# A change to a kernel

A Trainium2 kernel in raw Bass. Each change is traced through the code before it is run; then its result is given, and at the end why.

## The inputs

From the reference program:

~~~python
kernel_name = 'mk_early_fusion_embed_d1_tok_img768_r4_b86a06'
~~~

The reference program's inputs, by name, type and shape:

~~~text
x: float32 [8, 3, 112, 112]
x_txt: int32 [8, 512]
L0_tok_W_proj: float32 [192, 768]
L0_tok_b_proj: float32 [192]
L0_tok_gamma: float32 [192]
L0_tok_beta: float32 [192]
L0_txt_emb: float32 [8000, 192]
L0_txt_Wq: float32 [4, 192, 192]
L0_txt_bq: float32 [4, 192]
L0_txt_Wk: float32 [4, 192, 192]
L0_txt_bk: float32 [4, 192]
L0_txt_Wv: float32 [4, 192, 192]
L0_txt_bv: float32 [4, 192]
L0_txt_Wo: float32 [4, 192, 192]
L0_txt_bo: float32 [4, 192]
L0_txt_g1: float32 [4, 192]
L0_txt_bn1: float32 [4, 192]
L0_txt_W1: float32 [4, 192, 768]
L0_txt_bw1: float32 [4, 768]
L0_txt_W2: float32 [4, 768, 192]
L0_txt_bw2: float32 [4, 192]
L0_txt_g2: float32 [4, 192]
L0_txt_bn2: float32 [4, 192]
L0_attn_W_qkv: float32 [2304, 192]
L0_attn_scale: float32 [12]
L0_attn_W_out: float32 [192, 768]
L0_attn_b_out: float32 [192]
L0_ffn_gate_w: float32 [192, 8]
L0_ffn_w_up: float32 [8, 192, 768]
L0_ffn_b_up: float32 [8, 768]
L0_ffn_w_down: float32 [8, 768, 192]
L0_ffn_b_down: float32 [8, 192]
~~~

## The kernel

This version passes the check below. Parts that the changes do not touch are left out, as marked.

~~~python
import numpy as np
import concourse.bass as bass
from concourse import mybir
from contextlib import ExitStack
F32 = mybir.dt.float32
F32R = mybir.dt.float32r
BF16 = mybir.dt.bfloat16
I32 = mybir.dt.int32
U32 = mybir.dt.uint32
ALU = mybir.AluOpType
ACT = mybir.ActivationFunctionType
AX = mybir.AxisListType.X
B, IMG, TXT, D = 8, 49, 512, 192
N = IMG + TXT
P = 128
KC = 96
EPS = 1e-5
LAYERS, H1, DK = 4, 12, 16
FF = 768
H2, DH = 12, 64
EXPERTS = 8
VOCAB = 8000
BIG = 987654321.0
BASE = 16
# ... lines 25 to 29 left out
def embed_phase(nc, dram, tokens):
    TILES = B * TXT // P
# ... lines 32 to 34 left out
        sb = lambda n, s, d=F32: ctx.enter_context(nc.sbuf_tensor(n, s, d))
        sem = lambda n: ctx.enter_context(nc.semaphore(n))
        ids = sb("ids", [P, TILES], I32)
# ... lines 38 to 44 left out
        rows = sb("tok_rows", [P, 3, D])
# ... lines 46 to 54 left out
        ids_in, loaded, gathered, mm, dve, pool, stored = (
            sem(n) for n in ("ids_in", "tok_loaded", "gathered", "tok_mm", "tok_dve", "tok_pool", "tok_stored"))
        tick = sem("tok_tick")
        block = ctx.enter_context(nc.Block())
# ... lines 59 to 75 left out
        def _(g):
            g.wait_ge(dve, 4)
            for i in range(TILES):
                g.indirect_dma_start(words[:, i, :], None, dram["emb"],
                                     bass.IndirectOffsetOnAxis(ap=idu[:, i:i + 1], axis=0)).then_inc(gathered, 16)
            g.wait_ge(dve, 4 + 3 * IT)
            nc.gpsimd.memset(half[:, :], -0.5).then_inc(pool, 1)
            g.wait_ge(pool, 1)
            rsqrt_steps(nc, g, tick, rstd[0:98, :], mv[0:98, :, 1], var_eps[0:98, :], half[0:98, :], pool, 2)
            g.wait_ge(gathered, 16 * TILES)
            g.wait_ge(loaded, 64)
            for i in range(4):
                v = words[:, :, :].rearrange("p (b i) d -> p i b d", i=4)[:, i, :, :]
                nc.gpsimd.tensor_tensor(v, v, pos[:, i:i + 1, :].to_broadcast([P, B, D]), ALU.add).then_inc(pool, 1)
        @block.tensor
        def _(pe):
            pe.wait_ge(loaded, 64)
            for i in range(IT):
                for k in range(KT):
                    last = nc.tensor.matmul(ps[i][0:98, 0:D], patches[:, k, 98 * i:98 * i + 98], wproj[:, k, :],
                                            start=(k == 0), stop=(k == KT - 1))
                last.then_inc(mm, 1)
# ... lines 98 to 123 left out
RING = 3
def spread(main, side):
    out, done = [], 0
    for i, step in enumerate(main):
        out.append(step)
        due = len(side) * (i + 1) // len(main)
        out, done = out + side[done:due], due
    return out
class Counts:
    def __init__(self, steps, jobs, on_act, on_dve, start=None, first_job=0):
        self.steps, self.on_dve, self.first_job = steps, on_dve, first_job
        number = lambda kinds: {s: n for n, s in enumerate(x for x in steps if x[0] in kinds)}
        self.jobs = number(jobs)
# ... lines 137 to 142 left out
    def value(self, turn, name, step, turns_back=0):
        fixed = self.start[name] + self.tables[name][step] + 1 - turns_back * self.total(name)
        return turn * self.total(name) + fixed if self.looped else fixed
    looped = False
    def buffer(self, step):
        return (self.jobs[step] + self.first_job) % RING
    def freed(self, turn, step):
        j, order = self.jobs[step], list(self.jobs)
        if j < RING and not self.looped:
            return None
        before = order[j - RING]
        name = "dve" if before[0] in self.on_dve else "act"
        return name, self.value(turn, name, before, turns_back=1 if j < RING else 0)
class Region:
    def __init__(self, stage, past, steps, base, turn0, free, looped=False):
        self.stage, self.names, added = stage, stage.names, stage.added
        self.steps, self.turn0, self.looped, self.base, self.skip = steps, turn0, looped, base, len(past)
        every = self.every = past + steps
        self.where, self.sums = {}, {n: [0] for n in self.names}
        for i, step in enumerate(every):
# ... lines 163 to 165 left out
        free, used, opened, self.buffer, self.before = list(free), {}, {}, {}, {}
        self.free_at_start = None
        for i, step in enumerate(every):
# ... lines 169 to 185 left out
    def reached(self, it, name, i):
        fixed = self.base[name] + self.sums[name][i + 1] - self.sums[name][self.skip]
        return it * self.total(name) + fixed if self.looped else fixed
    def done(self, it, name, step, now):
        before = [i for i in self.where.get(step, []) if i < now + self.skip]
        return self.reached(it, name, before[-1]) if before else None
    def freed(self, it, now):
        i = self.before.get(now)
        if i is None:
            return None
        name = "dve" if self.every[i][0] in self.stage.on_dve else "act"
        return name, self.reached(it, name, i)
# ... lines 198 to 200 left out
ON_DVE = ("qk", "v", "max", "nt", "wo", "ft", "f2")
PARTS = {"v": 2, "wo": 2, "f1": 2, "f2": 4}
GROUP = 2
def half_steps(s, without=""):
# ... lines 205 to 215 left out
        step = next(left[k])
# ... lines 217 to 228 left out
    return step[0] not in PARTS or step[-1] == PARTS[step[0]] - 1
def first_part(step):
    return step[0] not in PARTS or step[-1] == 0
# ... lines 232 to 236 left out
def added(name, step):
    kind = step[0]
    if name == "pool":
        if kind == "split":
            return 4 if step[1] == "both" else 2
        return {"tx": 3, "wo": 2, "f2": 2, "res": 1, "ln": 3 if kind == "ln" and step[2] == 1 else 2}.get(kind, 0) * last_part(step)
    if name == "ln":
        return {"nt": 1, "wo": 8, "f2": 8, "ln": 4}.get(kind, 0) * last_part(step)
    return int(kind in {"mm": JOBS + ("pv",), "act": ON_ACT, "dve": ON_DVE}[name] and last_part(step))
class Encoder:
    names, on_dve = ("mm", "act", "dve", "ln", "pool"), ON_DVE
    added = staticmethod(added)
    @staticmethod
    def job(step):
        return None if step[0] not in JOBS else step[:-1] if step[0] in PARTS else step
    closes = staticmethod(last_part)
def encoder_phase(nc, dram, tokens):
# ... lines 254 to 264 left out
    with ExitStack() as ctx:
        sb = lambda n, s, d=F32: ctx.enter_context(nc.sbuf_tensor(n, s, d))
        sem = lambda n: ctx.enter_context(nc.semaphore(n))
        two = lambda n, s, d=F32: [sb(f"{n}{i}", s, d) for i in range(2)]
        ident = sb("ident", [P, P])
        raw = {"wqk": sb("wqk", [P, 2, 2 * D]), "w1": sb("w1", [P, 2, FF])}
        wqk, w1 = ([sb(f"{n}_{part}", raw[n].shape, F32R) for part in ("hi", "lo")] for n in ("wqk", "w1"))
# ... lines 272 to 277 left out
        rows = sb("enc_rows", [P, 6, D])
        h_in = two("h_in", [P, 4, D])
# ... lines 280 to 307 left out
        ring = [ctx.enter_context(nc.psum_tensor(f"ring{i}", [P, 2, 512], F32)) for i in range(RING)]
        acc = [ctx.enter_context(nc.psum_tensor(f"acc{i}", [P, 512], F32)) for i in range(2)]
        qk_dram = [nc.dram_tensor(f"qk_scratch{s}", [2, 2 * D, TXT], F32, kind="Internal").ap() for s in range(2)]
        fixed_in, mm, act, dve, ln, pool = (sem(n) for n in ("fixed_in", "mm", "act", "dve", "ln", "pool"))
# ... lines 312 to 314 left out
        h_loaded, res_in, spilled, max_in, stored = ([sem(f"{n}{s}") for s in range(2)] for n in
                                                     ("h_loaded", "res_in", "spilled", "max_in", "stored"))
        stacked = [[sem(f"stacked{s}_{g}") for g in range(3)] for s in range(2)]
        ones_set, tick = sem("ones_set"), sem("tick")
        h_dram = tokens[0:B * N, :].rearrange("(b n) d -> b n d", n=N)[:, IMG:N, :].rearrange(
            "b (i p) d -> b p i d", p=P)
        sems = {"mm": mm, "act": act, "dve": dve, "ln": ln, "pool": pool}
# ... lines 322 to 328 left out
        block = ctx.enter_context(nc.Block())
# ... lines 330 to 522 left out
                def link(ins):
                    at[0] += 1
                    ins.then_inc(ln, 1)
                    v.wait_ge(ln, ln_value())
# ... lines 527 to 719 left out
            def store(R, it, s, batch, now):
                await_step(sp, R, it, "pool", ("ln", s, 2), now)
                sp.sem_inc(tick, 1)
                sp.dma_start(h_dram[batch], h_out[:, :, :]).then_inc(stored[s], 16)
# ... lines 724 to 821 left out
TILES = [(i, min(P, N - P * i)) for i in range((N + P - 1) // P)]
# ... lines 823 to 829 left out
def batch_steps(without=""):
# ... lines 831 to 844 left out
    steps = [(k, next(left[k])) for k in A_ORDER]
    ahead = lambda x: x[0] in ("t", "ln") or x in (("lse", 0), ("maxt", 0)) or (
        x[0] in ("max", "sum") and x[1] < GH) or (x[0] == "qk" and x[2] < GH)
# ... lines 848 to 854 left out
class Attention:
    names, on_dve = ("mm", "act", "dve", "pool"), ("qk", "v", "maxt", "wo")
    on_pe = ("t", "qk", "v", "max", "maxt", "exp", "wo")
    @staticmethod
    def job(step):
        return ("max",) + step[1:] if step[0] == "sum" else step if step[0] in Attention.on_pe else None
    @staticmethod
    def closes(step):
        return step[0] != "max"
    @staticmethod
    def added(name, step):
        kind = step[0]
        if name == "pool":
            return int(kind == "exp" and step[1] % 2 == 1)
        if name == "act" and kind == "qk":
            return 2
        return int(kind in {"mm": Attention.on_pe + ("pv",), "act": ("t", "sum", "lse", "maxt", "exp"),
                            "dve": ("qk", "v", "max", "lse", "maxt", "take", "wo")}[name])
def flat(buf):
    return buf[:, :, :].rearrange("p a b -> p (a b)")[:, 512 - 2 * P:1024]
# ... lines 875 to 881 stand in the diff
    R_SECOND = Region(Attention, A_AHEAD + A_FIRST, A_BODY, R_FIRST.end(), 1, range(RING))
    R_LOOP = Region(Attention, A_BODY, A_BODY, R_SECOND.end(), 2, R_SECOND.free_at_start, looped=True)
# ... lines 884 to 888 left out
    with ExitStack() as ctx:
        sb = lambda n, s, d=F32: ctx.enter_context(nc.sbuf_tensor(n, s, d))
        sem = lambda n: ctx.enter_context(nc.semaphore("a_" + n))
        ident = sb("a_ident", [P, P])
# ... lines 893 to 901 left out
        xT = xT_and_shift[0:KC, :, :]
# ... lines 903 to 919 left out
        ring = [ctx.enter_context(nc.psum_tensor(f"a_ring{i}", [P, 2, 512], F32)) for i in range(RING)]
        acc = ctx.enter_context(nc.psum_tensor("a_acc", [P, 2, 512], F32))
        fixed_in, ready, loaded, loaded_again, mm, act, dve, ln, pool, stored = (sem(n) for n in (
# ... lines 923 to 929 stand in the diff
        def await_step(engine, R, it, name, step, now):
            value = R.done(it, name, step, now)
            if value is not None:
                engine.wait_ge(sems[name], value)
        def next_batch(R, h):
            return 1 if h < GH else 0
        block = ctx.enter_context(nc.Block())
        @block.sync
        def _(sp):
# ... lines 939 to 983 left out
            for dst, src in ((ident[:, :], dram["ident"]), (wqk[:, :, :], dram["a_wqk"]), (wv[:, :, :], dram["a_wv"]),
                             (wo[:, :, :], dram["a_wo"]), (b_out[:, :, :], dram["a_bout"].partition_broadcast(P)),
                             (scales[:, :], dram["a_scale"].partition_broadcast(P))):
                sp.dma_start(dst, src).then_inc(fixed_in, 16)
# ... lines 988 to 991 left out
            with sp.Fori(0, LOOPS) as it:
                steps(R_LOOP, it)
# ... lines 994 to 999 stand in the diff
                sp.wait_ge(placed[p], 48 * B)
        @block.gpsimd
# ... lines 1002 to 1126 left out
        def _(sc):
            def steps(R, it):
                for now, step in enumerate(R.steps):
# ... lines 1130 to 1157 left out
                    elif kind == "maxt":
                        g = step[1]
                        if g or R is not R_AHEAD:
                            sc.wait_ge(max_in[(g - 1) % GROUPS], per_batch(R, it, 32, 32))
                        nc.scalar.activation(shift_hi, flat(buf)[0:GH, 0:N], ACT.Copy).then_inc(act, 1)
                    elif kind == "exp":
                        h, i = step[1:]
                        r = TILES[i][1]
                        if h % 2 == 0:
# ... lines 1167 to 1172 stand in the diff
                steps(R, 0)
            with sc.Fori(0, LOOPS) as it:
# ... lines 1175 to 1261 left out
            for R in (R_FINAL, R_CLOSE):
                steps(R, 0)
# ... lines 1264 to 1273 stand in the diff
    assert turns * GT == T_ALL
    with ExitStack() as ctx:
        sb = lambda n, s, d=F32: ctx.enter_context(nc.sbuf_tensor(n, s, d))
# ... lines 1277 to 1283 stand in the diff
        logits = sb("r_logits", [P, GT, EXPERTS])
        stats = sb("r_stats", [P, GT, 6])
        mv = sb("r_mv", [P, GT, 2])
        rstd = sb("r_rstd", [P, GT])
        var_eps = sb("r_var_eps", [P, GT])
# ... lines 1289 to 1305 stand in the diff
                sp.dma_start(h[:, :, :], rows(fused, it)).then_inc(loaded, 16)
                sp.wait_ge(ln, it * (3 * GT) + (BASE + 3 * GT))
                sp.dma_start(rows(normed, it), xn[:, :, :]).then_inc(kept, 16)
# ... lines 1309 to 1315 stand in the diff
            with g.Fori(0, turns) as it:
                g.wait_ge(ln, it * (3 * GT) + (BASE + 2 * GT))
                rsqrt_steps(nc, g, tick, rstd[:, :], mv[:, :, 1], var_eps[:, :], half[:, :], rst, it * 2 + 1)
        @block.tensor
        def _(pe):
            pe.wait_ge(fixed_in, 32)
            with pe.Fori(0, turns) as it:
# ... lines 1323 to 1328 left out
                pe.wait_ge(xt_done, it + (BASE + 1))
                pe.wait_ge(lg_done, it + BASE)
                for i in range(GT):
                    for c in range(2):
                        last = nc.tensor.matmul(ps_g[:, EXPERTS * i:EXPERTS * i + EXPERTS], xT[:, c, P * i:P * i + P],
                                                gate_w[:, c, :], start=(c == 0), stop=(c == 1))
# ... lines 1335 to 1349 stand in the diff
                v.wait_ge(loaded, it * 16 + 16)
                for i in range(GT):
                    nc.vector.bn_stats(stats[:, i, :], h[:, i, :]).then_inc(ln, 1)
                v.wait_ge(ln, it * (3 * GT) + (BASE + GT))
# ... lines 1354 to 1356 left out
                v.wait_ge(rst, it * 2 + 2)
                v.wait_ge(kept, it * 32 + BASE)
                for i in range(GT):
                    nc.vector.tensor_scalar(xn[:, i, :], h[:, i, :], mv[:, i, 0:1], rstd[:, i:i + 1],
# ... lines 1361 to 1367 stand in the diff
        sem = lambda n: ctx.enter_context(nc.semaphore("p_" + n))
        logits = sb("p_logits", [P, T, E])
# ... lines 1370 to 1373 left out
        over = sb("p_over", [P, T, E, E])
# ... lines 1375 to 1378 left out
        before = sb("p_before", [P, P])
        ones = sb("p_ones", [P, P])
        run = [sb(f"p_run{k}", [P, T, E]) for k in range(2)]
        place = sb("p_place", [P, T, E])
        prod = [sb(f"p_prod{k}", [P, T, E]) for k in range(2)]
        slot_f = sb("p_slot_f", [P, 2, T])
        levels = sb("p_levels", [P, MOST])
        numbers = sb("p_numbers", [P, NBLOCKS])
        lane = sb("p_lane", [P, 1])
# ... lines 1388 to 1390 left out
        cum = sb("p_cum", [P, E, E])
        ends = sb("p_ends", [P, E])
# ... lines 1393 to 1404 stand in the diff
        def _(v):
            at = [0]
            def link(ins, name=None):
                at[0] += 1
                ins.then_inc(done, 1)
                v.wait_ge(done, at[0])
                if name:
                    progress[name] = at[0]
            tt = nc.vector.tensor_tensor
# ... lines 1414 to 1420 stand in the diff
            v.wait_ge(exp_done, 1)
            link(nc.vector.tensor_reduce(total[:, :], ex[:, :, :], AX, ALU.add))
            link(nc.vector.reciprocal(total[:, :], total[:, :]))
            link(tt(pr[:, :, :], ex[:, :, :], per_tile(total), ALU.mult))
            for e in range(E):
                mine = lambda n: pr[:, :, e:e + 1].to_broadcast([P, T, n])
                if e:
                    ins = tt(over[:, :, e, 0:e], pr[:, :, 0:e], mine(e), ALU.is_ge)
                if e < E - 1:
                    ins = tt(over[:, :, e, e + 1:E], pr[:, :, e + 1:E], mine(E - 1 - e), ALU.is_gt)
            link(ins)
            link(nc.vector.tensor_reduce(rank[:, :, :], over[:, :, :, :], AX, ALU.add))
            for k in range(2):
                ins = nc.vector.tensor_scalar(is_k[k][:, :, :], rank[:, :, :], float(k), None, ALU.is_equal)
            link(ins)
            for k in range(2):
                ins = tt(is_k[k][:, :, :], is_k[k][:, :, :], per_tile(valid), ALU.mult)
            link(ins)
            link(tt(sel[:, :, :], is_k[0][:, :, :], is_k[1][:, :, :], ALU.add), "selected")
            for k in range(2):
# ... lines 1441 to 1447 stand in the diff
            a, d = 0, 1
            while d < T:
# ... lines 1450 to 1463 left out
            for k in range(2):
                ins = tt(prod[k][:, :, :], is_k[k][:, :, :], place[:, :, :], ALU.mult)
            link(ins)
            for k in range(2):
                ins = nc.vector.tensor_reduce(slot_f[:, k, :], prod[k][:, :, :], AX, ALU.add)
            link(ins)
            link(nc.vector.tensor_copy(slot[:, :, :], slot_f[:, :, :]), "slots")
# ... lines 1471 to 1481 stand in the diff
            for dst, src in ((valid[:, :], dram["valid"]), (before[:, :], dram["before"]), (lane[:, :], dram["lane"]),
                             (levels[:, :], dram["levels"].partition_broadcast(P)),
# ... lines 1484 to 1493 stand in the diff
            nc.scalar.activation(ex[:, :, :], logits[:, :, :], ACT.Exp).then_inc(exp_done, 1)
        @block.tensor
        def _(pe):
            pe.wait_ge(fixed_in, 96)
            pe.wait_ge(done, progress["selected"])
            rhs = sel[:, :, :].rearrange("p t e -> p (t e)")
            nc.tensor.matmul(ps[0][:, 0:T * E], before[:, :], rhs, start=True, stop=True)
# ... lines 1501 to 1711 stand in the diff
    a = {k: np.asarray(v) for k, v in inputs.items()}
# ... lines 1713 to 1727 left out
    chunks = lambda w: w.reshape(w.shape[:-2] + (2, KC, w.shape[-1])).swapaxes(-3, -2)
# ... lines 1729 to 1758 left out
    arrays, dram = {}, {}
    for name, value in laid.items():
        arrays[f"in_{name}"] = con(value)
        dram[name] = nc.dram_tensor(f"in_{name}", value.shape, mybir.dt.from_np(value.dtype), kind="ExternalInput").ap()
# ... lines 1763 to 1766 left out
~~~

## The check

Each version is built for the chip and then run in the instruction-level simulator with its race detector on. The run must end, and the outputs must be finite and agree with the reference within bounds. A version can fail by a data race, a semaphore race, a deadlock, NaN or inf, wrong values, a read of memory that it has not written, or a refusal by the build. The simulator fills memory that was never written with NaN and refuses most reads of bytes that still belong to an earlier tile.

## Change 1, to the kernel above

~~~diff
--- before.py
+++ after.py
@@ -875,7 +875,7 @@
 def rows_of(t, b):
     v = t[0:t.shape[0] // N * N, :].rearrange("(b n) d -> b n d", n=N)
     return (v[:, 0:4 * P, :].rearrange("b (i p) d -> b p i d", p=P)[b], v[:, 4 * P:N, :][b])
-def attention_phase(nc, dram, tokens, fused):
+def attention_phase(nc, dram, tokens, fused, table):
     start = {n: BASE for n in Attention.names}
     R_AHEAD = Region(Attention, [], A_AHEAD, start, -1, range(RING))
     R_FIRST = Region(Attention, A_AHEAD, A_FIRST, R_AHEAD.end(), 0, range(RING))
@@ -923,7 +923,7 @@
             "fixed_in", "ready", "loaded", "loaded_again", "mm", "act", "dve", "ln", "pool", "stored"))
         placed = [sem(f"placed{p}") for p in range(PAIRS)]
         max_in = [sem(f"max_in{g}") for g in range(GROUPS)]
-        rst, pool_res, tick = sem("rst"), sem("pool_res"), sem("tick")
+        rst, pool_res, tick, made = sem("rst"), sem("pool_res"), sem("tick"), sem("made")
         sems = {"mm": mm, "act": act, "dve": dve, "pool": pool}
         def per_batch(R, it, each, more):
             return it * each + (R.turn0 * each + more)
@@ -994,6 +994,7 @@
             for R in (R_FINAL, R_CLOSE):
                 steps(R, 0)
             sp.wait_ge(stored, 32 * B + BASE)
+            sp.wait_ge(made, 16 * 7)
             for g in range(GROUPS):
                 sp.wait_ge(max_in[g], 32 * B)
             for p in range(PAIRS):
@@ -1167,6 +1168,14 @@
                             await_step(sc, R, it, "mm", ("pv", (h // 2 - 1) % PAIRS, i), now)
                         nc.scalar.activation(probs[i][0:r, h % 2, :], flat(buf)[0:r, 0:N], ACT.Exp).then_inc(act, 1)
             sc.sem_inc(act, BASE)
+            rows = table[:, :].rearrange("(e p) c -> p e c", p=P)
+            up = dram["wup_rows"].rearrange("(e k) (c f) -> c k e f", e=EXPERTS, c=2)
+            for dst, src in ((rows[0:KC, :, 0:FF], up[0]), (rows[KC:P, :, 0:FF], up[1, 0:P - KC]),
+                             (rows[0:D - P, :, FF:2 * FF], up[1, P - KC:KC]), (rows[D - P:P, :, FF:2 * FF], up[1, P - KC:KC]),
+                             (rows[:, :, WDOWN:BDOWN], dram["wdown_rows"].rearrange("(e p) c -> p e c", p=P)),
+                             (rows[:, :, BDOWN:BUP], dram["bdown"].partition_broadcast(P)),
+                             (rows[:, :, BUP:ROW], dram["bup_rows"].rearrange("(e p) c -> p e c", p=P))):
+                sc.dma_start(dst, src).then_inc(made, 16)
             sc.wait_ge(fixed_in, 96)
             sc.wait_ge(ready, 5)
             for R in (R_AHEAD, R_FIRST, R_SECOND):
@@ -1264,10 +1273,12 @@
 T_ALL = (B * N + P - 1) // P
 R_LAST = B * N - P * (T_ALL - 1)
 GT = 12
-BLOCK = 2 * P
+BLOCK = 4 * P
 NBLOCKS = (2 * B * N + EXPERTS * (BLOCK - 1)) // BLOCK
-PLACES = 4
-NBLOCKS += -NBLOCKS % PLACES
+XW = 208
+TABLES, XS = 4, 3
+WDOWN, BDOWN, BUP = 2 * FF, 2 * FF + 6 * D, 2 * FF + 7 * D
+ROW = BUP + 6
 MOST = (B * N + BLOCK - 1) // BLOCK
 def route_phase(nc, dram, fused, normed, logits_dram, slots_in):
     turns = T_ALL // GT
@@ -1277,7 +1288,8 @@
         sem = lambda n: ctx.enter_context(nc.semaphore("r_" + n))
         ident = sb("r_ident", [P, P])
         gate_w = sb("r_gate_w", [KC, 2, EXPERTS])
-        zeros = sb("r_zeros", [P, 1, D])
+        zeros = sb("r_zeros", [P, 4, XW])
+        lane = sb("r_lane", [P, 1])
         h = sb("r_h", [P, GT, D])
         xn = sb("r_xn", [P, GT, D])
         xT = sb("r_xT", [KC, 2, GT * P])
@@ -1289,17 +1301,18 @@
         half = sb("r_half", [P, GT])
         ps_t = ctx.enter_context(nc.psum_tensor("r_ps_t", [P, 2, GT * P], F32))
         ps_g = ctx.enter_context(nc.psum_tensor("r_ps_g", [P, 512], F32))
-        fixed_in, zeroed, padded, filled, loaded, ln, rst, mm_t, mm_g, xt_done, lg_done, kept, tick = (
-            sem(n) for n in ("fixed_in", "zeroed", "padded", "filled", "loaded", "ln", "rst", "mm_t", "mm_g", "xt", "lg",
+        fixed_in, lane_in, zeroed, padded, filled, loaded, ln, rst, mm_t, mm_g, xt_done, lg_done, kept, tick = (
+            sem(n) for n in ("fixed_in", "lane_in", "zeroed", "padded", "filled", "loaded", "ln", "rst", "mm_t", "mm_g", "xt", "lg",
                              "kept", "tick"))
-        rows = lambda t, k: t[:, :].rearrange("(g i p) d -> g p i d", p=P, i=GT)[k]
+        rows = lambda t, k: t[0:P * T_ALL, :].rearrange("(g i p) d -> g p i d", p=P, i=GT)[k]
         block = ctx.enter_context(nc.Block())
         @block.sync
         def _(sp):
             sp.dma_start(ident[:, :], dram["ident"]).then_inc(fixed_in, 16)
             sp.dma_start(gate_w[:, :, :], dram["gate_w"]).then_inc(fixed_in, 16)
+            sp.dma_start(lane[:, :], dram["lane"]).then_inc(lane_in, 16)
             sp.wait_ge(zeroed, 1)
-            sp.dma_start(fused[B * N:P * T_ALL, :], zeros[0:P - R_LAST, 0, :]).then_inc(padded, 16)
+            sp.dma_start(fused[B * N:B * N + P, :], zeros[:, 0, 0:D]).then_inc(padded, 16)
             sp.wait_ge(padded, 16)
             with sp.Fori(0, turns) as it:
                 sp.wait_ge(ln, it * (3 * GT) + BASE)
@@ -1309,7 +1322,7 @@
                 sp.wait_ge(lg_done, it + (BASE + 1))
                 sp.dma_start(rows(logits_dram, it), logits[:, :, :]).then_inc(kept, 16)
             sp.wait_ge(kept, 32 * turns + BASE)
-            sp.wait_ge(filled, 16)
+            sp.wait_ge(filled, 16 * NBLOCKS)
         @block.gpsimd
         def _(g):
             nc.gpsimd.memset(half[:, :], -0.5)
@@ -1335,15 +1348,18 @@
                 last.then_inc(mm_g, 1)
         @block.scalar
         def _(sc):
-            sc.wait_ge(zeroed, 1)
-            sc.dma_start(slots_in[:, :].rearrange("(p n) d -> p n d", p=P),
-                         zeros[:, :, :].to_broadcast([P, NBLOCKS * BLOCK // P, D])).then_inc(filled, 16)
+            sc.wait_ge(zeroed, 2)
+            for n in range(NBLOCKS):
+                sc.dma_start(slots_in[n * BLOCK:(n + 1) * BLOCK, :].rearrange("(p i) d -> p i d", i=4), zeros[:, :, :]).then_inc(filled, 16)
             with sc.Fori(0, turns) as it:
                 sc.wait_ge(mm_t, it + 1)
                 nc.scalar.activation(xT[:, :, :], ps_t[0:KC, :, :], ACT.Copy).then_inc(xt_done, 1)
         @block.vector
         def _(v):
             nc.vector.memset(zeros[:, :, :], 0.0).then_inc(zeroed, 1)
+            v.wait_ge(zeroed, 1)
+            v.wait_ge(lane_in, 16)
+            nc.vector.tensor_scalar(zeros[:, :, D], lane[:, :].to_broadcast([P, 4]), float(B * N), None, ALU.add).then_inc(zeroed, 1)
             for s in (ln, xt_done, lg_done, kept):
                 v.sem_inc(s, BASE)
             with v.Fori(0, turns) as it:
@@ -1361,7 +1377,7 @@
                                             ALU.subtract, ALU.mult).then_inc(ln, 1)
                 v.wait_ge(mm_g, it + 1)
                 nc.vector.tensor_copy(logits[:, :, :].rearrange("p i e -> p (i e)"), ps_g[:, 0:GT * EXPERTS]).then_inc(lg_done, 1)
-def place_phase(nc, dram, logits_dram, normed, slots_in, expert_rows, weight, slot):
+def place_phase(nc, dram, logits_dram, normed, slots_in, which):
     E, T = EXPERTS, T_ALL
     with ExitStack() as ctx:
         sb = lambda n, s, d=F32: ctx.enter_context(nc.sbuf_tensor(n, s, d))
@@ -1393,12 +1409,12 @@
         base = sb("p_base", [P, E])
         past = sb("p_past", [P, NBLOCKS, E])
         owner = sb("p_owner", [P, NBLOCKS])
-        rows_f = sb("p_rows_f", [P, 3, NBLOCKS])
-        rows_i = sb("p_rows_i", [P, NBLOCKS, 3], U32)
-        xn = sb("p_xn", [P, T, D])
+        slot = sb("p_slot", [P, 2, T], U32)
+        token = sb("p_token", [P, T])
+        xn = [sb(f"p_xn{k}", [P, T, XW]) for k in range(2)]
         ps = [ctx.enter_context(nc.psum_tensor(f"p_ps{k}", [P, 512], F32)) for k in range(2)]
-        fixed_in, lg_in, xn_in, done, exp_done, mm, kept, scattered = (
-            sem(n) for n in ("fixed_in", "lg_in", "xn_in", "done", "exp", "mm", "kept", "scattered"))
+        fixed_in, lg_in, xn_in, done, exp_done, mm, scattered = (
+            sem(n) for n in ("fixed_in", "lg_in", "xn_in", "done", "exp", "mm", "scattered"))
         block = ctx.enter_context(nc.Block())
         progress = {}
         @block.vector
@@ -1414,7 +1430,12 @@
             per_tile = lambda t: t[:, :].rearrange("p (i a) -> p i a", a=1).to_broadcast([P, T, E])
             nc.vector.memset(ones[:, :], 1.0)
             nc.vector.memset(over[:, :, :, :], 0.0)
+            for k in range(2):
+                ins = nc.vector.memset(xn[k][:, :, D + 2:XW], 0.0)
+            link(ins)
             v.wait_ge(fixed_in, 96)
+            link(nc.vector.tensor_scalar(token[:, 0:NBLOCKS], numbers[:, :], float(P), lane[:, 0:1], ALU.mult, ALU.add))
+            link(nc.vector.tensor_scalar(token[:, NBLOCKS:T], token[:, 0:T - NBLOCKS], float(P * NBLOCKS), None, ALU.add))
             v.wait_ge(lg_in, 16)
             link(nc.vector.tensor_reduce(top[:, :], logits[:, :, :], AX, ALU.max))
             link(tt(logits[:, :, :], logits[:, :, :], per_tile(top), ALU.subtract), "shifted")
@@ -1441,7 +1462,8 @@
                 ins = tt(prod[k][:, :, :], is_k[k][:, :, :], pr[:, :, :], ALU.mult)
             link(ins)
             for k in range(2):
-                ins = nc.vector.tensor_reduce(weight[:, k, :], prod[k][:, :, :], AX, ALU.add)
+                nc.vector.tensor_copy(xn[k][:, :, D], token[:, :])
+                ins = nc.vector.tensor_reduce(xn[k][:, :, D + 1], prod[k][:, :, :], AX, ALU.add)
             link(ins)
             v.wait_ge(mm, 1)
             link(nc.vector.tensor_copy(run[0][:, :, :].rearrange("p t e -> p (t e)"), ps[1][:, 0:T * E]))
@@ -1471,11 +1493,8 @@
             link(tt(past[:, :, :], ends[:, :].rearrange("p (a e) -> p a e", a=1).to_broadcast([P, NBLOCKS, E]),
                     numbers[:, :].rearrange("p (n a) -> p n a", a=1).to_broadcast([P, NBLOCKS, E]), ALU.is_le))
             link(nc.vector.tensor_reduce(owner[:, :], past[:, :, :], AX, ALU.add))
-            link(nc.vector.tensor_scalar(rows_f[:, 2, :], owner[:, :], float(E - 1), None, ALU.min))
-            for k, per in enumerate((KC, P)):
-                ins = nc.vector.tensor_scalar(rows_f[:, k, :], rows_f[:, 2, :], float(per), lane[:, 0:1], ALU.mult, ALU.add)
-            link(ins)
-            link(nc.vector.tensor_copy(rows_i[:, :, :].rearrange("p n k -> p k n"), rows_f[:, :, :]), "rows")
+            link(nc.vector.tensor_scalar(owner[:, :], owner[:, :], float(E - 1), float(P), ALU.min, ALU.mult))
+            link(nc.vector.tensor_scalar(which[:, :], owner[:, :], lane[:, 0:1], None, ALU.add))
         @block.sync
         def _(sp):
             sp.dma_start(logits[:, :, :], logits_dram[:, :].rearrange("(t p) e -> p t e", p=P)).then_inc(lg_in, 16)
@@ -1484,10 +1503,8 @@
                              (numbers[:, :], dram["numbers"].partition_broadcast(P)),
                              (upto[:, :, :], dram["upto"].partition_broadcast(P))):
                 sp.dma_start(dst, src).then_inc(fixed_in, 16)
-            sp.dma_start(xn[:, :, :], normed[:, :].rearrange("(t p) d -> p t d", p=P)).then_inc(xn_in, 16)
-            sp.wait_ge(done, progress["rows"])
-            sp.dma_start(expert_rows[:, :].rearrange("(n p) k -> p n k", p=P), rows_i[:, :, :]).then_inc(kept, 16)
-            sp.wait_ge(kept, 16)
+            for k in range(2):
+                sp.dma_start(xn[k][:, :, 0:D], normed[:, :].rearrange("(t p) d -> p t d", p=P)).then_inc(xn_in, 16)
         @block.scalar
         def _(sc):
             sc.wait_ge(done, progress["shifted"])
@@ -1501,211 +1518,187 @@
             nc.tensor.matmul(ps[1][:, 0:T * E], ones[:, :], rhs, start=True, stop=True).then_inc(mm, 1)
         @block.gpsimd
         def _(g):
-            g.wait_ge(xn_in, 16)
+            g.wait_ge(xn_in, 32)
             g.wait_ge(done, progress["slots"])
             for i in range(T):
                 r = P if i < T - 1 else R_LAST
                 for k in range(2):
                     g.indirect_dma_start(slots_in, bass.IndirectOffsetOnAxis(ap=slot[0:r, k, i:i + 1], axis=0),
-                                         xn[0:r, i, :], None).then_inc(scattered, 16)
+                                         xn[k][0:r, i, :], None).then_inc(scattered, 16)
             g.wait_ge(scattered, 32 * T)
-def block_steps():
-    out = [("t", 0)]
-    for b in range(PLACES):
-        out += [("up", b, m) for m in range(4)]
-        out += [("t", b + 1)] if b + 1 < PLACES else []
-        out += [("up", b, 4), ("up", b, 5)]
-        out += [("down", b, 0), ("down", b, 1)]
-    return out
-def blocks_phase(nc, dram, slots_in, slots_out, expert_rows):
-    C = Counts(block_steps(), ("t", "up", "down"), ("up",), ("t", "down"))
-    C.looped = True
-    assert len(C.jobs) % RING == 0 and NBLOCKS % PLACES == 0
-    turns = NBLOCKS // PLACES
+BUFFERS = 8
+def blocks_steps():
+    ahead = lambda n: [("hi", n, 0), ("hi", n, 1), ("lo", n, 0), ("lo", n, 1), ("t", n, 0), ("t", n, 1)]
+    out = ahead(0)
+    for n in range(NBLOCKS):
+        turn = [("up", n, 0), ("hi", n + 1, 0), ("up", n, 1), ("down", n - 1, 0), ("t", n + 1, 0), ("up", n, 2), ("hi", n + 1, 1),
+                ("lo", n + 1, 0), ("t", n + 1, 1), ("up", n, 3), ("down", n - 1, 1), ("lo", n + 1, 1), ("up", n, 4), ("up", n, 5)]
+        out += [x for x in turn if 0 <= x[1] < NBLOCKS]
+    return out + [("down", NBLOCKS - 1, 0), ("down", NBLOCKS - 1, 1)]
+class Blocks:
+    names, on_dve = ("mm", "act", "dve"), ("t", "down")
+    @staticmethod
+    def job(step):
+        return step if step[0] in ("t", "up", "down") else None
+    @staticmethod
+    def closes(step):
+        return True
+    @staticmethod
+    def added(name, step):
+        return {"mm": {"t": 1, "up": 1, "down": 1}, "act": {"up": 1, "hi": 1}, "dve": {"t": 2, "down": 2, "lo": 1}}[name].get(step[0], 0)
+def blocks_phase(nc, dram, table_dram, slots_in, fused, which):
+    R = Region(Blocks, [], blocks_steps(), {n: 0 for n in Blocks.names}, 0, range(BUFFERS))
+    LAST = len(R.steps)
+    reached = lambda name, step: R.done(0, name, step, LAST)
     with ExitStack() as ctx:
         sb = lambda n, s, d=F32: ctx.enter_context(nc.sbuf_tensor(n, s, d))
-        each = lambda n, s, d=F32: [sb(f"m_{n}{b}", s, d) for b in range(PLACES)]
+        each = lambda k, n, s, d=F32: [sb(f"m_{n}{b}", s, d) for b in range(k)]
         sem = lambda n: ctx.enter_context(nc.semaphore("m_" + n))
+        LOW = D - P
         ident = sb("m_ident", [P, P])
-        which = each("which", [P, 3], U32)
-        wup = each("wup", [KC, 2, FF])
-        wdown = each("wdown", [P, 6, D])
-        bup = each("bup", [P, 6])
-        bdown = each("bdown", [P, D])
-        x = each("x", [P, 2, D])
-        xT = each("xT", [KC, 2, BLOCK])
-        hid = each("hid", [P, 6, BLOCK])
-        y = each("y", [P, 2, D])
-        ring = [ctx.enter_context(nc.psum_tensor(f"m_ring{i}", [P, 2, 512], F32)) for i in range(RING)]
-        fixed_in, mm, act, dve, tick = (sem(n) for n in ("fixed_in", "mm", "act", "dve", "tick"))
-        which_in, gathered, x_in, stored = ([sem(f"{n}{b}") for b in range(PLACES)] for n in ("which_in", "gathered", "x_in", "stored"))
-        sems = {"mm": mm, "act": act, "dve": dve}
+        table = each(TABLES, "table", [P, ROW])
+        w_hi = each(2, "wup_hi", [P, 2, FF], F32R)
+        w_lo = each(2, "wup_lo", [P, 2, FF], F32R)
+        x = each(XS, "x", [P, 4, XW])
+        ids = sb("m_ids", [P, NBLOCKS, 4], U32)
+        x_hi = each(2, "x_hi", [P, 2, BLOCK], F32R)
+        x_lo = each(2, "x_lo", [P, BLOCK], F32R)
+        hid = each(2, "hid", [P, 6, BLOCK])
+        y = each(2, "y", [P, 4, D])
+        ring = [ctx.enter_context(nc.psum_tensor(f"m_ring{i}", [P, 512], F32)) for i in range(BUFFERS)]
+        fixed_in, mm, act, dve, scattered = (sem(n) for n in ("fixed_in", "mm", "act", "dve", "scattered"))
+        gathered, x_in = [sem(f"gathered{b}") for b in range(TABLES)], [sem(f"x_in{b}") for b in range(XS)]
+        sems = {"act": act, "dve": dve}
         block = ctx.enter_context(nc.Block())
-        of_block = lambda t, n: t[:, :].rearrange("(n i p) d -> n p i d", p=P, i=2)[n]
         @block.sync
         def _(sp):
             sp.dma_start(ident[:, :], dram["ident"]).then_inc(fixed_in, 16)
-            with sp.Fori(0, turns) as it:
-                for b in range(PLACES):
-                    sp.wait_ge(dve, C.value(it, "dve", ("down", b, 1), turns_back=1))
-                    sp.sem_inc(tick, 1)
-                    sp.dma_start(which[b][:, :], expert_rows[:, :].rearrange("(n p) k -> n p k", p=P)[it * PLACES + b]).then_inc(which_in[b], 16)
-                    sp.dma_start(x[b][:, :, :], of_block(slots_in, it * PLACES + b)).then_inc(x_in[b], 16)
+            for n in range(NBLOCKS):
+                if n >= XS:
+                    sp.wait_ge(dve, reached("dve", ("down", n - XS, 1)))
+                rows = slots_in[n * BLOCK:(n + 1) * BLOCK, :].rearrange("(p i) d -> p i d", i=4)
+                sp.dma_start(x[n % XS][:, :, :], rows).then_inc(x_in[n % XS], 16)
         @block.gpsimd
         def _(g):
-            with g.Fori(0, turns) as it:
-                for b in range(PLACES):
-                    g.wait_ge(which_in[b], it * 16 + 16)
-                    g.wait_ge(dve, C.value(it, "dve", ("down", b, 1), turns_back=1))
-                    g.sem_inc(tick, 1)
-                    for dst, table, k, r in ((wup[b][:, :, :].rearrange("p c f -> p (c f)"), "wup_rows", 0, KC),
-                                             (wdown[b][:, :, :].rearrange("p k d -> p (k d)"), "wdown_rows", 1, P),
-                                             (bup[b][:, :], "bup_rows", 1, P), (bdown[b][:, :], "bdown", 2, P)):
-                        g.indirect_dma_start(dst, None, dram[table],
-                                             bass.IndirectOffsetOnAxis(ap=which[b][0:r, k:k + 1], axis=0)).then_inc(gathered[b], 16)
+            def gather(n):
+                g.indirect_dma_start(table[n % TABLES][:, :], None, table_dram,
+                                     bass.IndirectOffsetOnAxis(ap=which[:, n:n + 1], axis=0)).then_inc(gathered[n % TABLES], 16)
+            for n in range(TABLES):
+                gather(n)
+            for n in range(NBLOCKS):
+                for j in range(2):
+                    g.wait_ge(dve, reached("dve", ("down", n, j)))
+                    if n and j == 0:
+                        g.wait_ge(scattered, 64 * n)
+                    for i in (2 * j, 2 * j + 1):
+                        g.indirect_dma_start(fused, bass.IndirectOffsetOnAxis(ap=ids[:, n, i:i + 1], axis=0),
+                                             y[n % 2][:, i, :], None, compute_op=ALU.add).then_inc(scattered, 16)
+                if n + TABLES < NBLOCKS:
+                    gather(n + TABLES)
+            g.wait_ge(scattered, 64 * NBLOCKS)
         @block.tensor
         def _(pe):
             pe.wait_ge(fixed_in, 16)
-            with pe.Fori(0, turns) as it:
-                for step in C.steps:
-                    kind, b = step[0], step[1]
-                    buf = ring[C.buffer(step)]
-                    name, value = C.freed(it, step)
-                    pe.wait_ge(sems[name], value)
-                    if kind == "t":
-                        pe.wait_ge(x_in[b], it * 16 + 16)
-                        for c in range(2):
-                            for i in range(2):
-                                last = nc.tensor.transpose(buf[0:KC, 0, BLOCK * c + P * i:BLOCK * c + P * i + P],
-                                                           x[b][:, i, KC * c:KC * c + KC], ident[:, :])
-                    elif kind == "up":
-                        m = step[2]
-                        if m == 0:
-                            pe.wait_ge(gathered[b], it * 64 + 64)
-                            pe.wait_ge(dve, C.value(it, "dve", ("t", b)))
-                        for c in range(2):
-                            last = nc.tensor.matmul(buf[:, 0, 0:BLOCK], wup[b][:, c, P * m:P * m + P], xT[b][:, c, :],
-                                                    start=(c == 0), stop=(c == 1))
-                    else:
-                        i = step[2]
-                        if i == 0:
-                            pe.wait_ge(act, C.value(it, "act", ("up", b, 5)))
+            for now, step in enumerate(R.steps):
+                kind, n, m = step
+                if kind not in ("t", "up", "down"):
+                    continue
+                buf = ring[R.buffer[now]]
+                freed = R.freed(0, now)
+                if freed:
+                    pe.wait_ge(sems[freed[0]], freed[1])
+                if kind == "t":
+                    pe.wait_ge(x_in[n % XS], 16 * (n // XS) + 16)
+                    k, cols = ((P, slice(0, P)), (LOW, slice(P, D)))[m]
+                    for i in range(4):
+                        last = nc.tensor.transpose(buf[0:k, P * i:P * i + P], x[n % XS][:, i, cols], ident[:, :])
+                elif kind == "up":
+                    if m == 0:
+                        pe.wait_ge(act, reached("act", ("hi", n, 1)))
+                        pe.wait_ge(dve, max(reached("dve", ("lo", n, 1)), reached("dve", ("t", n, 1))))
+                    f, hi, lo, xh, xl = slice(P * m, P * m + P), w_hi[n % 2], w_lo[n % 2], x_hi[n % 2], x_lo[n % 2]
+                    for i, (w, v) in enumerate(((hi[:, 0, f], xh[:, 0, :]), (hi[:, 0, f], xl[:, :]), (lo[:, 0, f], xh[:, 0, :]),
+                                                (hi[:, 1, f], xh[:, 1, :]), (lo[0:LOW, 1, f], xh[0:LOW, 1, :]))):
+                        last = nc.tensor.matmul(buf[:, 0:BLOCK], w, v, start=(i == 0), stop=(i == 4))
+                else:
+                    if m == 0:
+                        pe.wait_ge(act, reached("act", ("up", n, 5)))
+                    for i in (2 * m, 2 * m + 1):
                         for k in range(6):
-                            last = nc.tensor.matmul(buf[:, 0, 0:D], hid[b][:, k, P * i:P * i + P], wdown[b][:, k, :],
+                            last = nc.tensor.matmul(buf[:, D * (i % 2):D * (i % 2) + D], hid[n % 2][:, k, P * i:P * i + P],
+                                                    table[n % TABLES][:, WDOWN + D * k:WDOWN + D * k + D],
                                                     start=(k == 0), stop=(k == 5))
-                    last.then_inc(mm, 1)
+                last.then_inc(mm, 1)
         @block.scalar
         def _(sc):
-            def store(it, b):
-                sc.wait_ge(dve, C.value(it, "dve", ("down", b, 1)))
-                sc.sem_inc(tick, 1)
-                sc.dma_start(of_block(slots_out, it * PLACES + b), y[b][:, :, :]).then_inc(stored[b], 16)
-            sc.sem_inc(act, BASE)
-            with sc.Fori(0, turns) as it:
-                for step in C.steps:
-                    kind, b = step[0], step[1]
-                    if kind != "up":
-                        continue
-                    buf = ring[C.buffer(step)]
-                    sc.wait_ge(mm, C.value(it, "mm", step))
-                    m = step[2]
+            for now, step in enumerate(R.steps):
+                kind, n, m = step
+                if kind == "hi":
                     if m == 0:
-                        sc.wait_ge(gathered[b], it * 64 + 64)
-                    nc.scalar.activation(hid[b][:, m, :], buf[:, 0, 0:BLOCK], ACT.Gelu, bias=bup[b][:, m:m + 1]).then_inc(act, 1)
-                    if m == 5 and b:
-                        store(it, b - 1)
-                store(it, PLACES - 1)
-            for b in range(PLACES):
-                sc.wait_ge(stored[b], turns * 16 + BASE)
+                        sc.wait_ge(gathered[n % TABLES], 16 * (n // TABLES) + 16)
+                    nc.scalar.activation(w_hi[n % 2][:, m, :], table[n % TABLES][:, FF * m:FF * m + FF], ACT.Copy).then_inc(act, 1)
+                elif kind == "up":
+                    sc.wait_ge(mm, reached("mm", step))
+                    nc.scalar.activation(hid[n % 2][:, m, :], ring[R.buffer[now]][:, 0:BLOCK], ACT.Gelu,
+                                         bias=table[n % TABLES][:, BUP + m:BUP + m + 1]).then_inc(act, 1)
         @block.vector
         def _(v):
-            for s in (mm, dve, *stored):
-                v.sem_inc(s, BASE)
-            with v.Fori(0, turns) as it:
-                for step in C.steps:
-                    if step[0] == "up":
-                        continue
-                    b, buf = step[1], ring[C.buffer(step)]
-                    if step[0] == "t":
-                        v.wait_ge(mm, C.value(it, "mm", step))
-                        nc.vector.tensor_copy(xT[b][:, :, :].rearrange("p c n -> p (c n)"), buf[0:KC, 0, :]).then_inc(dve, 1)
-                        continue
-                    i = step[2]
-                    if i == 0:
-                        v.wait_ge(stored[b], it * 16 + BASE)
-                        v.wait_ge(gathered[b], it * 64 + 64)
-                    v.wait_ge(mm, C.value(it, "mm", step))
-                    nc.vector.tensor_tensor(y[b][:, i, :], buf[:, 0, 0:D], bdown[b][:, :], ALU.add).then_inc(dve, 1)
-def combine_phase(nc, fused, slots_out, weight, slot, out_dram):
-    T, CH = T_ALL, 6
-    chunks = T // CH
+            for now, step in enumerate(R.steps):
+                kind, n, m = step
+                if kind == "lo":
+                    v.wait_ge(act, reached("act", ("hi", n, m)))
+                    r = (P, LOW)[m]
+                    nc.vector.tensor_tensor(w_lo[n % 2][0:r, m, :], table[n % TABLES][0:r, FF * m:FF * m + FF],
+                                            w_hi[n % 2][0:r, m, :].bitcast(F32), ALU.subtract).then_inc(dve, 1)
+                elif kind == "t":
+                    buf, xh = ring[R.buffer[now]], x_hi[n % 2]
+                    v.wait_ge(mm, reached("mm", step))
+                    r = (P, LOW)[m]
+                    if m == 0:
+                        nc.vector.tensor_copy(ids[:, n, :], x[n % XS][:, :, D])
+                    nc.vector.tensor_copy(xh[0:r, m, :], buf[0:r, 0:BLOCK]).then_inc(dve, 1)
+                    v.wait_ge(dve, reached("dve", step) - 1)
+                    low = x_lo[n % 2][:, :] if m == 0 else xh[LOW:P, 1, :]
+                    nc.vector.tensor_tensor(low, buf[0:r, 0:BLOCK], xh[0:r, m, :].bitcast(F32), ALU.subtract).then_inc(dve, 1)
+                elif kind == "down":
+                    if m == 0 and n >= 2:
+                        v.wait_ge(scattered, 64 * (n - 1))
+                    v.wait_ge(mm, reached("mm", step))
+                    out = y[n % 2][:, 2 * m:2 * m + 2, :]
+                    bias = table[n % TABLES][:, BDOWN:BDOWN + D].rearrange("p (i d) -> p i d", i=1).to_broadcast([P, 2, D])
+                    nc.vector.tensor_tensor(out, ring[R.buffer[now]][:, 0:2 * D].rearrange("p (i d) -> p i d", i=2), bias,
+                                            ALU.add).then_inc(dve, 1)
+                    v.wait_ge(dve, reached("dve", step) - 1)
+                    share = x[n % XS][:, 2 * m:2 * m + 2, D + 1:D + 2].to_broadcast([P, 2, D])
+                    nc.vector.tensor_tensor(out, out, share, ALU.mult).then_inc(dve, 1)
+def finish_phase(nc, fused, out_dram):
     with ExitStack() as ctx:
-        sb = lambda n, s, d=F32: ctx.enter_context(nc.sbuf_tensor(n, s, d))
-        sem = lambda n: ctx.enter_context(nc.semaphore("c_" + n))
-        h = sb("c_h", [P, T, D])
-        got = [sb(f"c_got{k}", [P, T, D]) for k in range(2)]
-        h_in, set_up, done, stored = (sem(n) for n in ("h_in", "set_up", "done", "stored"))
-        gathered = [sem(f"gathered{c}") for c in range(chunks)]
-        rows = lambda t, c: t[0:P * (T - 1), :].rearrange("(t p) d -> p t d", p=P)[:, CH * c:min(CH * c + CH, T - 1), :]
+        stored = ctx.enter_context(nc.semaphore("f_stored"))
         block = ctx.enter_context(nc.Block())
-        @block.gpsimd
-        def _(g):
-            g.wait_ge(set_up, 1)
-            for i in range(T):
-                r = P if i < T - 1 else R_LAST
-                for k in range(2):
-                    g.indirect_dma_start(got[k][0:r, i, :], None, slots_out,
-                                         bass.IndirectOffsetOnAxis(ap=slot[0:r, k, i:i + 1], axis=0)).then_inc(gathered[i // CH], 16)
-        @block.vector
-        def _(v):
-            for k in range(2):
-                ins = nc.vector.memset(got[k][:, T - 1, :], 0.0)
-            ins.then_inc(set_up, 1)
-            v.wait_ge(h_in, 16)
-            at = 0
-            for c in range(chunks):
-                v.wait_ge(gathered[c], 32 * CH)
-                t = slice(CH * c, CH * c + CH)
-                for k in range(2):
-                    w = weight[:, k, t].rearrange("p (i a) -> p i a", a=1).to_broadcast([P, CH, D])
-                    ins = nc.vector.tensor_tensor(got[k][:, t, :], got[k][:, t, :], w, ALU.mult)
-                ins.then_inc(done, 1)
-                for k in range(2):
-                    at += 1
-                    v.wait_ge(done, at)
-                    nc.vector.tensor_tensor(h[:, t, :], h[:, t, :], got[k][:, t, :], ALU.add).then_inc(done, 1)
-                at += 1
-                v.wait_ge(done, at)
         @block.sync
         def _(sp):
-            sp.dma_start(h[:, :, :], fused[:, :].rearrange("(t p) d -> p t d", p=P)).then_inc(h_in, 16)
-            for c in range(chunks):
-                sp.wait_ge(done, 3 * c + 3)
-                last = min(CH * c + CH, T - 1)
-                sp.dma_start(rows(out_dram, c), h[:, CH * c:last, :]).then_inc(stored, 16)
-            sp.dma_start(out_dram[P * (T - 1):B * N, :], h[0:R_LAST, T - 1, :]).then_inc(stored, 16)
-            sp.wait_ge(stored, 16 * (chunks + 1))
-def experts_phase(nc, dram, fused, out_dram):
+            flat = lambda t: t.rearrange("r d -> (r d)").rearrange("(p f) -> p f", p=P)
+            sp.dma_start(flat(out_dram[0:B * N, :]), flat(fused[0:B * N, :])).then_inc(stored, 16)
+            sp.wait_ge(stored, 16)
+def experts_phase(nc, dram, fused, table, out_dram):
     internal = lambda n, s, d=F32: nc.dram_tensor(n, s, d, kind="Internal").ap()
     normed = internal("normed", [P * T_ALL, D])
     logits = internal("gate_logits", [P * T_ALL, EXPERTS])
-    slots_in = internal("slots_in", [NBLOCKS * BLOCK, D])
-    slots_out = internal("slots_out", [NBLOCKS * BLOCK, D])
-    expert_rows = internal("expert_rows", [NBLOCKS * P, 3], U32)
+    slots_in = internal("slots_in", [NBLOCKS * BLOCK, XW])
     with ExitStack() as ctx:
-        weight = ctx.enter_context(nc.sbuf_tensor("weight", [P, 2, T_ALL], F32))
-        slot = ctx.enter_context(nc.sbuf_tensor("slot", [P, 2, T_ALL], U32))
+        which = ctx.enter_context(nc.sbuf_tensor("which", [P, NBLOCKS], U32))
         route_phase(nc, dram, fused, normed, logits, slots_in)
-        place_phase(nc, dram, logits, normed, slots_in, expert_rows, weight, slot)
-        blocks_phase(nc, dram, slots_in, slots_out, expert_rows)
-        combine_phase(nc, fused, slots_out, weight, slot, out_dram)
+        place_phase(nc, dram, logits, normed, slots_in, which)
+        blocks_phase(nc, dram, table, slots_in, fused, which)
+        finish_phase(nc, fused, out_dram)
 def build(nc, dram, out):
     tokens = nc.dram_tensor("tokens", [(B + 1) * N, D], F32, kind="Internal").ap()
-    fused = nc.dram_tensor("fused", [P * T_ALL, D], F32, kind="Internal").ap()
+    fused = nc.dram_tensor("fused", [B * N + P, D], F32, kind="Internal").ap()
+    table = nc.dram_tensor("expert_table", [EXPERTS * P, ROW], F32, kind="Internal").ap()
     embed_phase(nc, dram, tokens)
     encoder_phase(nc, dram, tokens)
-    attention_phase(nc, dram, tokens, fused)
-    experts_phase(nc, dram, fused, out.rearrange("b n d -> (b n) d"))
+    attention_phase(nc, dram, tokens, fused, table)
+    experts_phase(nc, dram, fused, table, out.rearrange("b n d -> (b n) d"))
 def kernel(**inputs):
     import concourse.bacc as _bacc
     from concourse.bass_utils import run_bass_kernel_spmd as _run
~~~

### Trace

1. Hunks in order.
   - `attention_phase` gains `table` and semaphore `made`. The sync queue waits `made` for 16*7, and the scalar queue issues seven DRAM-to-DRAM copies.
   - `BLOCK` becomes 512, and `XW`, `TABLES`, `XS`, `WDOWN`, `BDOWN`, `BUP` and `ROW` are new.
   - Route: `zeros` is [P,4,208], `lane` and `lane_in` are new, and `slots_in` is filled by NBLOCKS DMAs.
   - Place: two `xn` buffers carry a token id and a weight; `which` replaces `expert_rows`.
   - `blocks_phase` is rewritten, unrolled over a `Region` with 8 PSUM rings, and ends in an accumulating scatter into `fused`.
   - `finish_phase` replaces combine. `fused` gets B*N+P rows.

2. Constants. B*N = 4488, T_ALL = 36, R_LAST = 8. NBLOCKS = (8976 + 8*511)//512 = 13064//512 = 25. WDOWN = 1536, BDOWN = 1536+1152 = 2688, BUP = 2880, ROW = 2886. `rows_of` takes 4616//561 = 8 batches, so 4488 rows still.

3. Is every byte of `expert_table` written? Columns 0:768 get partitions 0..95 from `up[0]` and 96..127 from `up[1, 0:32]`. Columns 768:1536 get `up[1, 32:96]` twice, on 0..63 and 64..127. The three remaining column ranges are 1536:2688, 2688:2880 and 2880:2886. Seven DMAs each add 16 and `sp.wait_ge(made, 16 * 7)` needs 112. The table is whole before the phase ends.

4. Route. `memset(zeros)` raises `zeroed` to 1; the sync DMA then reads `zeros[:, 0, 0:D]` while the vector engine writes `zeros[:, :, D]`. Is that a race? Columns 0..191 against column 192 share no byte. The scalar queue waits `zeroed` 2, after the id column 4488+lane. `lane_in` reaches 16 before the read of `lane`. `fused` rows 4488..4615 are zeroed, and `rows` reads 0..4607. The wait on `filled` is 16*25 for 25 DMAs.

5. Place. `token[:, 0:25]` is numbers*128+lane and `token[:, 25:36]` adds 3200 to the first 11 columns, with a `link` between them. This needs `numbers` to hold 0..24; its host line is left out, though the use `ends <= numbers` feeding an expert count fits block numbers. `fixed_in` counts six DMAs, 96. Each `xn[k]` gets 0:192 by DMA, column 192 token, 193 weight, and 194:208 zeros. The scatter waits `xn_in` 32 and `slots`, so all 208 columns are written. `which` is min(owner,7)*128+lane, below 1024. The removed `rows` progress name has no remaining reader.

6. Space in blocks: tables 46176, w_hi and w_lo 24576, x 9984, x_hi and x_lo 12288, hid 24576, y 6144, and under 1.1 KB of small tiles. That is about 125 KB per partition. PSUM is 8 rings of one bank, exactly eight.

7. The arithmetic of `up`. Five matmuls go into one bank. The fourth contracts `hi[:, 1]`, whose halves repeat rows 128..191, with `xh[:, 1]`, which holds the high part on 0..63 and the low part on 64..127. The fifth uses `lo[0:64, 1]`. Together they give hi*hi + hi*lo + lo*hi over K = 192. No operand row is unwritten: `lo[64:128, 1]` is never read.

8. Two groups in one bank for `down`: columns 0:192 finish k = 5 before 192:384 starts. The Trainium skill's PSUM page says a starting matmul clears the written bits of the bank and leaves the data, so the finished sum survives.

9. Weight buffers. `hi(n,0)` sits after `up(n-1,0)` on the scalar engine, which waited `mm` for that step. The tensor engine's matmuls complete in order, so all of `up(n-2)` is done. For n = 2, w_hi[0] is free of `up(0)`. `lo(n)` waits `act` of `hi(n,m)` and inherits that order. `t(n,0)` comes after `up(n-1,1)`, so x_hi[n%2] is free as well.

10. `up(n,0)` waits `hi(n,1)`, and the max of `lo(n,1)` and `t(n,1)`. Within `t`, the copy increments, `reached - 1` is waited, then the subtract reads. The `ids` copy carries no increment, but later increments on the same engine cover it before the scatter.

11. hid[n%2]: `down(n-2)` precedes `up(n,0)` in the tensor engine's order, and the scalar engine waits `mm` for `up(n,0)`. Table slot n%4: `gather(n + TABLES)` follows the wait for `down(n,1)`, the last reader. x slot: loading waits `down(n-3,1)`, after the multiply by `share`.

12. y[n%2]: `scattered >= 64*(n-1)` for n >= 2. Block n-1 is issued only after `64*(n-1)` is met, so in-flight increments cannot fill the count early. For n = 2 it is 64; for n = 24 it is 1472; the end is 1600.

13. Deadlock? At turn n, `hi(n+1)` needs the gather issued after `down(n-3,1)`, which sits in turn n-2. `t(n+1)` needs x after `down(n-2,1)`, in turn n-1. Every wait points back. The ring waits point eight jobs back, by the printed `freed`; lines 169 to 185 are left out.

14. Can two accumulating scatters meet on one row? Within a block, an expert has a token once, and blocks are separated by `64 * n`. Padding slots carry 4488+p, distinct inside one DMA. Across i = 0..3 of one block, however, slot 4p+i padded gives the same row 4488+p, and these four DMAs carry no wait between them on `scattered`.

15. The consequence of step 14. Padding weight is 0, so y is 0 and every lost addition is an addition of 0. Rows from 4488 on are never copied out. The values cannot go wrong. By the skill's DMA page the accesses are unordered on the chip. Whether the detector resolves computed row addresses of one queue is not settled by the printed lines; the 72 unordered scatters into `slots_in` only show that it does not charge whole tensors.

16. Finish: 4488*192 = 861696 = 128*6732, and both sides flatten alike. The residual is already in `fused`.

17. Weighing. Orders, counts, shapes and values all close. The riskiest new access is the in-block pair of scatters on the dump rows: a possible data race, harmless in value and not certain to be reported. Real token rows are closed by `g.wait_ge(scattered, 64 * n)`. The forecast is that the version passes, with a data race as the main alternative.

Verdict before the run: it passes the check (chance of passing: 64 in 100).

### Result

The version failed with a data race.

~~~text
RaceCondition: Single-core race (core 0)
READ(fused) without proper synchronization with prior op WRITE(fused) that updates m_scattered to 80, but this READ only waited on m_scattered >= 64. Both are SDMA packets (numbered per (queue, engine) ring, over the whole run, in the order their producers registered them): prior is packet #113 on SWDGE queue 0 (qPoolDynamic) engine 8; current is packet #114 on SWDGE queue 0 (qPoolDynamic) engine 8: same ring (engine 8), but no packet from #113 up to (not including) #114 carries DMB, and a bit on the later packet itself orders nothing before it. Remedy: DMB on the earlier packet (or one betwee [cut]
Prior Instruction I-15667 :  PL DMACopy out=[dt.float32@fused_set:[[192, 4616], [1, 192]]] in=[dt.float32@m_y1_set:[[768, 128], [1, 192]], dt.uint32@m_ids_set+4:[[100, 128], [1, 1]], R[Pool_last_index_15665]] queue=qPoolDynamic mode=Copy oob_is_err=True cce_op=AluOpType.add single_packet=False ant_dge_precooked=False  update:S[m_scattered]+=16
Current Instruction I-15670 :  PL DMACopy out=[dt.float32@fused_set:[[192, 4616], [1, 192]]] in=[dt.float32@m_y1_set+192:[[768, 128], [1, 192]], dt.uint32@m_ids_set+5:[[100, 128], [1, 1]], R[Pool_last_index_15668]] queue=qPoolDynamic mode=Copy oob_is_err=True cce_op=AluOpType.add single_packet=False ant_dge_precooked=False  update:S[m_scattered]+=16
~~~

## Trying a fix

Step 14 found it. Packets #113 and #114 are block 1's i = 0 and i = 1 scatters (`m_ids_set+4`, `+5`): the first raises `m_scattered` to 80, the second waited only 64. Repair: give every i its own zeroed dump rows; cut message's barrier remedy unused.

~~~diff
--- before.py
+++ after.py
@@ -1312,6 +1312,6 @@
             sp.dma_start(gate_w[:, :, :], dram["gate_w"]).then_inc(fixed_in, 16)
             sp.dma_start(lane[:, :], dram["lane"]).then_inc(lane_in, 16)
-            sp.wait_ge(zeroed, 1)
-            sp.dma_start(fused[B * N:B * N + P, :], zeros[:, 0, 0:D]).then_inc(padded, 16)
+            sp.wait_ge(zeroed, 2)
+            sp.dma_start(fused[B * N:B * N + 4 * P, :].rearrange("(i p) d -> p i d", p=P), zeros[:, :, 0:D]).then_inc(padded, 16)
             sp.wait_ge(padded, 16)
             with sp.Fori(0, turns) as it:
@@ -1360,5 +1360,7 @@
             v.wait_ge(zeroed, 1)
             v.wait_ge(lane_in, 16)
-            nc.vector.tensor_scalar(zeros[:, :, D], lane[:, :].to_broadcast([P, 4]), float(B * N), None, ALU.add).then_inc(zeroed, 1)
+            for i in range(4):
+                ins = nc.vector.tensor_scalar(zeros[:, i, D:D + 1], lane[:, :], float(B * N + P * i), None, ALU.add)
+            ins.then_inc(zeroed, 1)
             for s in (ln, xt_done, lg_done, kept):
                 v.sem_inc(s, BASE)
@@ -1694,5 +1696,5 @@
 def build(nc, dram, out):
     tokens = nc.dram_tensor("tokens", [(B + 1) * N, D], F32, kind="Internal").ap()
-    fused = nc.dram_tensor("fused", [B * N + P, D], F32, kind="Internal").ap()
+    fused = nc.dram_tensor("fused", [B * N + 4 * P, D], F32, kind="Internal").ap()
     table = nc.dram_tensor("expert_table", [EXPERTS * P, ROW], F32, kind="Internal").ap()
     embed_phase(nc, dram, tokens)
~~~

Padding ids become 4488 + 128*i + p, so the four scatters of a block share no row, and blocks stay parted by `64 * n`. All 512 dump rows are zeroed before use. `fused` has 5000 rows, and 5000//561 is still 8 in `rows_of`. Waiting for `zeroed` 2 cannot deadlock, since the `lane` load is issued earlier. The main risk is a later fault that the early race hid. Chance of passing: 83 in 100.

The patched version passed the check.

The run confirms that separate dump rows remove the race and that the check finds no other fault behind it; the patched version was not run on a chip. This cures the fault with no wait added between scatters. It takes 384 more `fused` rows, and `sp.wait_ge(zeroed, 2)` orders the dump-row zeroing after the id fill. The zeroing reads columns 0 to 191 and the id fill writes column 192, so the two share no byte and the cure does not rest on that wait; no run tested the patch without it. That `lane` holds 0 to 127 rests on a left-out host line.

## Why change 1 failed

The deciding rule is on the Trainium skill's DMA page: an accumulate reads its destination and writes it later, and nothing holds the bytes in between, even on one ring. Before the change no printed DMA accumulated into `fused`: the blocks stored to their own rows of `slots_out`, and the combine phase added on the vector engine. A chip would lose only additions of 0 (weight 0, finite data) to rows never copied out, so the code shows no harm to the output.

The trace in hindsight. Step 14 reached the exact fault: "these four DMAs carry no wait between them". Step 15 then set it aside with "is not settled by the printed lines", and step 17 ranked it as merely possible.

The assumption left untested was that the detector might not resolve row ids. Step 15's own evidence spoke against that: a checker that charges unordered indirect writes at all, yet passes 36*2 = 72 of them into `slots_in`, must separate them by row, and equal rows are then charged. The patched version, whose four scatters still carry no wait on `scattered` between them, bears this out.

The harmless zero value was also given weight, although the check counts unordered accesses to the same bytes, at least one of them a write, as a race whatever they carry. The padding slots were never counted: 25*512 - 8976 = 3824, against 25*128 = 3200 groups of four slots that shared an id. Some group therefore holds two of them, whatever the routing. The space total, 123744 bytes plus small tiles, the semaphore values in step 12 and the order of waits in step 13 hold.

To carry over. When an accumulating DMA is issued with no wait between it and another DMA on the same tensor, compute the rows of every entry, padding included, across the DMAs as well as within one. A row that both of them write, unordered, races even when the values added are zero.
